# A change to a kernel

A Trainium2 kernel in raw Bass. Each change is traced through the code before it is run; then its result is given, and at the end why.

## The inputs

From the reference program:

~~~python
kernel_name = 'mk_flamingo_gated_d2_seqx_r4_3fc0b2'
~~~

The reference program's inputs, by name, type and shape:

~~~text
x: float32 [8, 112, 256]
ctx_1024: float32 [8, 375, 256]
mask_BxS_ik0: int32 [8, 112]
mask_BxS_ff1: float32 [8, 112]
mask_BxS2_ik0: int32 [8, 375]
g_xattn: float32 [2]
g_ffn: float32 [2]
L0_xattn_wq: float32 [256, 256]
L0_xattn_wk: float32 [256, 256]
L0_xattn_wv: float32 [256, 256]
L0_xattn_wo: float32 [256, 256]
L0_xattn_bq: float32 [256]
L0_xattn_bk: float32 [256]
L0_xattn_bv: float32 [256]
L0_xattn_bo: float32 [256]
L0_ffn_W: float32 [8, 256, 256]
L0_ffn_b: float32 [8, 256]
L0_ffn_Wg: float32 [8, 256]
L0_ffn_bg: float32 [8]
L1_xattn_Ws: float32 [256, 256]
L1_xattn_W: float32 [256, 256]
L1_xattn_w: float32 [256, 1]
L1_xattn_b: float32 [1, 256]
L1_xattn_Wcw: float32 [1, 256]
L1_xattn_bcw: float32 [1]
L1_xattn_Wcb: float32 [1, 256]
L1_xattn_bcb: float32 [1]
L1_ffn_mosa_router_w: float32 [256, 8]
L1_ffn_mosa_wqkv: float32 [256, 8, 192]
L1_ffn_mosa_wo: float32 [512, 256]
L1_ffn_dense_wqkv: float32 [256, 8, 192]
L1_ffn_dense_wo: float32 [512, 256]
~~~

## The kernel

This version passes the check below. Parts that the changes do not touch are left out, as marked.

~~~python
import concourse.bass as bass
from concourse import mybir
from contextlib import ExitStack
F32 = mybir.dt.float32
I32 = mybir.dt.int32
U32 = mybir.dt.uint32
ALU = mybir.AluOpType
ACT = mybir.ActivationFunctionType
AX_X = mybir.AxisListType.X
B, T, D = 8, 112, 256
TC = 375
DC = D // 128
PAIRS = B // 2
KT = 125
NKT = TC // KT
H0, DH0, PAD0 = 16, 16, 32
NE = 8
NH, HP = 8, 64
ROT = 32
KSEL = T // 8
CH = 16
NCH = -(-TC // (2 * CH))
TCP = NCH * 2 * CH
FRONT = TCP - TC
NPAIRS = B * NCH
PACK = 512
SEG = 8
POOL_ROWS = 6
RING = 4
LOWEST = -3.4028234663852886e38
MASKED = -1e30
CONST = {}
_at = 0
# ... lines 34 to 36 left out
    _at += _n
NCONST = _at
class Attention:
    def __init__(self, sem, name, bufs, tiles, nh, keys, kt, scale):
        self.tiles, self.nh, self.keys, self.kt, self.scale = tiles, nh, keys, kt, scale
        self.nkt = keys // kt
        self.ident, self.score_ps, self.probsT_ps = bufs["ident"], bufs["score_ps"], bufs["probsT_ps"]
        self.score_sb, self.probsT_sb = bufs["score_sb"], bufs["probsT_sb"]
        self.max_sb, self.sum_sb, self.recip_sb = bufs["max_sb"], bufs["sum_sb"], bufs["recip_sb"]
        self.scores_full = sem(name + "_scores_full")
        self.scores_taken = [sem(f"{name}_scores_taken{s}") for s in range(2)]
        self.max_ready = sem(name + "_max_ready")
        self.shifted = sem(name + "_shifted")
        self.exp_ready = sem(name + "_exp_ready")
        self.sum_ready = sem(name + "_sum_ready")
        self.recip_ready = sem(name + "_recip_ready")
        self.probs_ready = sem(name + "_probs_ready")
        self.probsT_full = [sem(f"{name}_probsT_full{s}") for s in range(RING)]
        self.probsT_taken = [sem(f"{name}_probsT_taken{s}") for s in range(2)]
        self.values_done = [sem(f"{name}_values_done{s}") for s in range(2)]
    def tile(self, g):
        return self.score_sb[0:T, g % RING, 0:self.nh * self.keys]
    def heads(self, g):
        return self.tile(g).rearrange("p (h k) -> p h k", h=self.nh)
    def tensor(self, pe, i, scores, values, after):
        n = self.nh * self.nkt
        def do_scores(g):
            pe.wait_ge(self.scores_taken[g % 2], i * (self.tiles // 2) + g // 2)
            scores(g, self.score_ps[g % 2]).then_inc(self.scores_full, 1)
        def do_transposes(g):
            pe.wait_ge(self.probs_ready, i * self.tiles + g + 1)
            pe.wait_ge(self.probsT_taken[g % 2], i * (self.tiles // 2) + g // 2)
            for j in range(n):
                last = pe.transpose(self.probsT_ps[g % 2][0:self.kt, j * T:(j + 1) * T],
                                    self.tile(g)[:, j * self.kt:(j + 1) * self.kt], self.ident[0:T, 0:T])
            last.then_inc(self.probsT_full[g % RING], 1)
        for g in range(RING):
            do_scores(g)
        for g in range(self.tiles):
            do_transposes(g)
            if g + RING < self.tiles:
                do_scores(g + RING)
            pe.wait_ge(self.probsT_taken[g % 2], i * (self.tiles // 2) + g // 2 + 1)
            values(g, self.probsT_sb[g % 2]).then_inc(self.values_done[g % 2], 1)
            after(g)
    def vector(self, dve, i, mask, after):
        def first(g):
            dve.wait_ge(self.scores_full, i * self.tiles + g + 1)
            dve.wait_ge(self.probsT_full[g % RING], i * (self.tiles // RING) + g // RING)
            ps = self.score_ps[g % 2][0:T, 0:self.nh * self.keys].rearrange("p (h k) -> p h k", h=self.nh)
            dve.tensor_tensor(self.heads(g), ps, mask(g), ALU.add).then_inc(self.scores_taken[g % 2], 1)
            dve.wait_ge(self.scores_taken[g % 2], i * (self.tiles // 2) + g // 2 + 1)
            dve.tensor_reduce(self.max_sb[0:T, g % RING, 0:self.nh], self.heads(g), AX_X, ALU.max)\
               .then_inc(self.max_ready, 1)
        def second(g):
            dve.wait_ge(self.exp_ready, i * self.tiles + g + 1)
            dve.tensor_reduce(self.sum_sb[0:T, g % RING, 0:self.nh], self.heads(g), AX_X, ALU.add)\
               .then_inc(self.sum_ready, 1)
            dve.wait_ge(self.sum_ready, i * self.tiles + g + 1)
            dve.reciprocal(self.recip_sb[0:T, g % RING, 0:self.nh], self.sum_sb[0:T, g % RING, 0:self.nh])\
               .then_inc(self.recip_ready, 1)
        for g in range(RING):
            first(g)
        for g in range(self.tiles):
            second(g)
            if g + RING < self.tiles:
                first(g + RING)
            after(g)
    def gpsimd(self, pool, i, before, after):
        def shift(g):
            before(g)
            pool.wait_ge(self.max_ready, i * self.tiles + g + 1)
            m = self.max_sb[0:T, g % RING, 0:self.nh].unsqueeze(2).to_broadcast([T, self.nh, self.keys])
            pool.tensor_tensor(self.heads(g), self.heads(g), m, ALU.subtract).then_inc(self.shifted, 1)
        def divide(g):
            pool.wait_ge(self.recip_ready, i * self.tiles + g + 1)
            r = self.recip_sb[0:T, g % RING, 0:self.nh].unsqueeze(2).to_broadcast([T, self.nh, self.keys])
            pool.tensor_tensor(self.heads(g), self.heads(g), r, ALU.mult).then_inc(self.probs_ready, 1)
        for g in range(RING):
            shift(g)
        for g in range(self.tiles):
            divide(g)
            if g + RING < self.tiles:
                shift(g + RING)
            after(g)
    def scalar(self, act, i, after):
        def exp(g):
            act.wait_ge(self.shifted, i * self.tiles + g + 1)
            act.activation(self.tile(g), self.tile(g), ACT.Exp, scale=self.scale).then_inc(self.exp_ready, 1)
        def take(g):
            act.wait_ge(self.probsT_full[g % RING], i * (self.tiles // RING) + g // RING + 1)
            act.wait_ge(self.values_done[g % 2], i * (self.tiles // 2) + g // 2)
            cols = self.nh * self.nkt * T
            act.activation(self.probsT_sb[g % 2][0:self.kt, 0:cols], self.probsT_ps[g % 2][0:self.kt, 0:cols],
                           ACT.Copy).then_inc(self.probsT_taken[g % 2], 1)
        for g in range(RING):
            exp(g)
        for g in range(self.tiles):
            take(g)
            if g + RING < self.tiles:
                exp(g + RING)
            after(g)
class Chain:
    def __init__(self, eng, sem, i, per, scratch=None):
        self.eng, self.sem, self.base, self.per, self.n, self.scratch = eng, sem, i * per, per, 0, scratch
    def __call__(self, ins, carry=False):
        self.n += 1
        ins.then_inc(self.sem, 1)
        self.eng.wait_ge(self.sem, self.base + self.n)
        if carry:
            self.eng.memset(self.scratch, 0.0)
    def end(self):
        assert self.n == self.per, (self.n, self.per)
def flamingo_kernel(nc, a, out):
    ctx = ExitStack()
    with ctx:
        scope = [ctx]
        def sb(name, shape, dt=F32):
            return scope[-1].enter_context(nc.sbuf_tensor(name, shape, dt))
        def stage_buffers():
            scope.append(ExitStack())
        def end_stage_buffers():
            scope.pop().close()
        sems = {}
        def sem(name):
            if name not in sems:
                sems[name] = ctx.enter_context(nc.semaphore(name))
            return sems[name]
        X = sb("X", [T, B, D])
        XN = [sb(f"XN{u}", [T, D]) for u in range(2)]
# ... lines 167 to 169 left out
        XT = [sb(f"XT{u}", [128, DC, T]) for u in range(2)]
        CT = [sb(f"CT{u}", [128, DC, TC]) for u in range(2)]
# ... lines 172 to 174 left out
        scratch = sb("scratch", [T, 1])
        var_eps = sb("var_eps", [T, 2, 2])
        ps = [ctx.enter_context(nc.psum_tensor(f"bank{n}", [128, 512], F32)) for n in range(8)]
        def const(name, rows=128):
            lo, hi = CONST[name]
            return consts[0:rows, lo:hi]
        ident = const("ident")
        att_bufs = bufs = dict(
            ident=ident, score_ps=[ps[4], ps[5]], probsT_ps=[ps[6], ps[7]],
            score_sb=sb("score_sb", [T, RING, 4 * KT]), max_sb=sb("max_sb", [T, RING, 4]),
            sum_sb=sb("sum_sb", [T, RING, 4]), recip_sb=sb("recip_sb", [T, RING, 4]),
            probsT_sb=[sb(f"probsT_sb{s}", [128, 4 * T]) for s in range(2)])
        bqk0 = sb("bqk0", [128, 2, DC])
# ... lines 188 to 201 left out
        G = [sb(f"G{u}", [T, NE]) for u in range(2)]
        GT = [sb(f"GT{u}", [NE, T]) for u in range(2)]
        Y = sb("Y", [T, D])
# ... lines 205 to 213 left out
        XNA = sb("XNA", [T, B, D])
# ... lines 215 to 232 left out
        KBD = [sb(f"KBD{u}", [128, H0 * KT]) for u in range(2)]
        V0 = [sb(f"V0{u}", [128, NKT, H0, PAD0]) for u in range(2)]
        MB = [sb(f"MB{u}", [T, TC]) for u in range(2)]
        O0 = sb("O0", [128, 4 * T])
        QBD = [sb(f"QBD{s}", [128, T]) for s in range(2)]
        end_stage_buffers()
        stage_buffers()
        FT = sb("FT", [128, DC, B * T])
        TT = sb("TT", [128, DC, B * TCP])
        H = [sb(f"H{v}", [128, DC, CH, T]) for v in range(2)]
        R = [sb(f"R{v}", [128, 4 * T]) for v in range(2)]
        RHO = sb("RHO", [T, B * TCP])
        weighed = [sb(f"weighed{u}", [T, 2, TC]) for u in range(2)]
        W = [sb(f"W{u}", [T, D]) for u in range(2)]
        soft = sb("soft", [T, 7, B])
        E = [sb(f"E{u}", [T, TC]) for u in range(2)]
# ... lines 249 to 252 left out
        RA = sb("RA", [T, 2, NH, ROT])
        RB = sb("RB", [T, 2, NH, ROT])
# ... lines 255 to 258 left out
        SC = sb("SC", [NH, B, T])
# ... lines 260 to 262 left out
        IDX = sb("IDX", [NH, B, KSEL])
        VAL = sb("VAL", [NH, B, KSEL])
        BD = sb("BD", [NH, NH, T])
        POSC = sb("POSC", [T, NH])
        GATE = sb("GATE", [T, NH])
        POSB = sb("POSB", [T, NH, T])
        OH = sb("OH", [T, NH, B, KSEL])
        OHB = sb("OHB", [T, B, NH, KSEL])
        MM = sb("MM", [T, NH, T])
        XG = sb("XG", [128, DC, NH, B, KSEL])
        CS = sb("CS", [T, NH, 2 * ROT])
        POSN = sb("POSN", [T, B])
        Z = sb("Z", [T, NH, D])
        Z2 = sb("Z2", [T, B, D])
        OHR = [sb(f"OHR{u}", [T, T]) for u in range(2)]
# ... lines 278 to 303 left out
        def link(dve, ins):
            steps["n"] += 1
            ins.then_inc(dve_step, 1)
            dve.wait_ge(dve_step, steps["n"])
        def layer_norm(dve, pair, n, taken):
            for u in range(2):
                dve.bn_stats(bn[:, u, :], X[:, bass.ds(2 * pair + u, 1), :]).then_inc(ln_step, 1)
# ... lines 311 to 314 left out
            dve.wait_ge(ln_step, n * 4 + 4)
            dve.tensor_scalar(var_eps[:, 0, :], mv[:, :, 1], 1e-5, None, ALU.add).then_inc(stats_ready, 1)
            dve.wait_ge(rstd_ready, n + 1)
            taken()
            for u in range(2):
                dve.tensor_scalar(XN[u][:, :], X[:, bass.ds(2 * pair + u, 1), :].rearrange("p o d -> p (o d)"),
                                  mv[:, u, 0:1], rstd[:, u:u + 1], ALU.subtract, ALU.mult).then_inc(xn_ready, 1)
        def layer_norm_root(pool, n):
            pool.wait_ge(stats_ready, n + 1)
            pool.tensor_tensor(rstd[:, :], var_eps[:, 0, :], var_eps[:, 1, :], ALU.pow).then_inc(rstd_ready, 1)
        def transpose_xn(pe, b, n, u, bank, full):
            pe.wait_ge(xn_ready, n + 1)
            for c in range(DC):
                last = pe.transpose(bank[:, c * T:(c + 1) * T], XN[u][:, c * 128:(c + 1) * 128], ident[0:T, 0:T])
            last.then_inc(full, 1)
        def cross0(nkt):
            nm = "x"
            keys = nkt * KT
            nh = 4 if nkt == 1 else 1
            tiles = 2 * H0 // nh
            per = tiles // 2
            att = Attention(sem, nm, att_bufs, tiles, nh, keys, KT, DH0 ** -0.5)
            kturns = 1 if nkt == 1 else DC
            AT, BT = 1 + kturns, 1 + nkt
            a_full, a_taken = sem(nm + "_a_full"), sem(nm + "_a_taken")
# ... lines 340 to 345 left out
            def sync(sp):
                for u in range(2):
                    sp.dma_start(CT[u][:, :, :], a["ctxT"][:, :, u * TC:(u + 1) * TC]).then_inc(ctx0_in[u], 16)
                with sp.Fori(1, PAIRS) as i:
                    for u in range(2):
                        sp.wait_ge(b_full, (i - 1) * (2 * BT) + (u + 1) * BT)
                        sp.dma_start(CT[u][:, :, :], a["ctxT"][:, :, bass.ds((2 * i + u) * TC, TC)])\
                          .then_inc(ctx0_in[u], 16)
            def tensor(pe):
                with pe.Fori(0, PAIRS) as i:
# ... lines 356 to 383 left out
                    def scores(g, bank):
# ... lines 385 to 397 left out
                        return pe.matmul(bank[0:T, 0:keys], QBD[g % 2][:, :], KT0[u][:, e, :],
                                         start=True, stop=True)
                    def values(g, probsT):
                        u, j = g // per, g % per
                        if j == 0:
                            pe.wait_ge(b_taken, i * (2 * BT) + (u + 1) * BT)
                            pe.wait_ge(o_taken, 2 * i + u)
                        for h in range(nh):
                            head = j * nh + h
                            r, q = PAD0 * (head % 4), head // 4
                            for k in range(nkt):
                                last = pe.matmul(ps[2][r:r + PAD0, q * T:(q + 1) * T], V0[u][0:KT, k, head, :],
                                                 probsT[0:KT, (h * nkt + k) * T:(h * nkt + k + 1) * T],
                                                 start=(k == 0), stop=(k == nkt - 1))
                        return last
                    def after(g):
                        u, j = g // per, g % per
                        if j == per - 1:
                            b = 2 * i + u
                            pe.wait_ge(o_taken, b + 1)
                            pe.wait_ge(y_taken, b)
                            for q in range(4):
                                pe.matmul(ps[3][0:T, 0:D], O0[:, q * T:(q + 1) * T], wo0[:, q, :],
                                          start=(q == 0), stop=False)
                            pe.matmul(ps[3][0:T, 0:D], const("ones")[0:1, 0:T], bo0[:, :], start=False, stop=True)\
                              .then_inc(y_full, 1)
                    att.tensor(pe, i, scores, values, after)
            def scalar(act):
                with act.Fori(0, PAIRS) as i:
                    for u in range(2):
                        at = i * (2 * AT) + u * AT
                        act.wait_ge(a_full, at + 1)
                        act.activation(XT[u][:, :, :].rearrange("p c t -> p (c t)"), ps[0][:, 0:DC * T], ACT.Copy)\
                           .then_inc(a_taken, 1)
                        for k in range(kturns):
                            act.wait_ge(a_full, at + 2 + k)
                            es = range(DC) if nkt == 1 else [k]
                            for j, e in enumerate(es):
                                last = act.activation(KT0[u][:, e, 0:keys], ps[0][:, j * keys:(j + 1) * keys],
                                                      ACT.Identity, bias=bqk0[:, 1, e:e + 1])
                            last.then_inc(a_taken, 1)
                    def after(g):
                        if g % per == per - 1:
                            b = 2 * i + g // per
                            act.wait_ge(att.values_done[g % 2], i * (tiles // 2) + g // 2 + 1)
                            act.wait_ge(y_full, b)
                            act.activation(O0[:, :], ps[2][:, 0:4 * T], ACT.Copy).then_inc(o_taken, 1)
                    att.scalar(act, i, after)
            def vector(dve):
                with dve.Fori(0, PAIRS) as i:
                    for u in range(2):
                        b = 2 * i + u
                        bt = i * (2 * BT) + u * BT
                        dve.tensor_scalar(MB[u][:, 0:keys], const("keyidx", T)[:, 0:keys],
                                          last_key[:, bass.ds(b, 1)], LOWEST, ALU.is_gt, ALU.mult)\
                           .then_inc(mask_ready, 1)
                        dve.wait_ge(b_full, bt + 1)
                        for e in range(DC):
                            last = dve.tensor_scalar(QT0[u][:, e, :], ps[1][:, e * T:(e + 1) * T],
                                                     bqk0[:, 0, e:e + 1], None, ALU.add)
                        last.then_inc(b_taken, 1)
                        for k in range(nkt):
                            dve.wait_ge(b_full, bt + 2 + k)
                            dve.tensor_tensor(V0[u][0:KT, k, :, 0:DH0],
                                              ps[1][0:KT, 0:D].rearrange("p (h d) -> p h d", h=H0),
                                              bv0[0:KT, :].rearrange("p (h d) -> p h d", h=H0), ALU.add)\
                               .then_inc(b_taken, 1)
                    def mask(g):
                        if g % per == 0:
                            dve.wait_ge(mask_ready, 2 * i + g // per + 1)
                        return MB[g // per][:, 0:keys].unsqueeze(1).to_broadcast([T, nh, keys])
                    def after(g):
                        if g % per == per - 1:
                            b = 2 * i + g // per
                            dve.wait_ge(y_full, b + 1)
                            xb = X[:, bass.ds(b, 1), :].rearrange("p o d -> p (o d)")
                            dve.scalar_tensor_tensor(xb, ps[3][0:T, 0:D], tanh_gates[:, 0:1], xb,
                                                     ALU.mult, ALU.add).then_inc(y_taken, 1)
                        if g == per - 1:
                            layer_norm(dve, (i + 1) & (PAIRS - 1), i + 1,
                                       lambda: dve.wait_ge(a_full, i * (2 * AT) + AT + 1))
                    att.vector(dve, i, mask, after)
            def gpsimd(pool):
                with pool.Fori(0, PAIRS) as i:
                    for u in range(2):
                        pool.wait_ge(a_taken, i * (2 * AT) + (u + 1) * AT)
                        if nkt > 1:
                            continue
                        for e in range(DC):
                            k = KT0[u][:, e, 0:KT].unsqueeze(1).to_broadcast([128, 8, KT])
                            m = const("headmask").unsqueeze(2).to_broadcast([128, 8, KT])
                            last = pool.tensor_tensor(
                                KBD[u][:, e * 8 * KT:(e + 1) * 8 * KT].rearrange("p (h k) -> p h k", h=8), k, m, ALU.mult)
                        last.then_inc(kbd_ready, 1)
                    def before(g):
                        if nkt == 1:
                            return
                        u, head = g // per, g % per
                        if head == 0:
                            pool.wait_ge(b_taken, i * (2 * BT) + u * BT + 1)
                        pool.wait_ge(att.scores_taken[g % 2], i * (tiles // 2) + g // 2)
                        pool.tensor_tensor(QBD[g % 2][:, :], QT0[u][:, head // 8, :],
                                           const("headmask")[:, head % 8:head % 8 + 1].to_broadcast([128, T]), ALU.mult)\
                            .then_inc(qbd_ready, 1)
                    def after(g):
                        if g == per - 1:
                            layer_norm_root(pool, i + 1)
                    att.gpsimd(pool, i, before, after)
# ... lines 506 to 601 left out
        def experts_gpsimd(pool):
            with pool.Fori(0, PAIRS) as i:
                layer_norm_root(pool, PAIRS + i + 1)
# ... lines 605 to 677 left out
        def steps_loop(eng, pair, last=None):
            pairs = eng.value_load(pairs_of[0:1, 0:1], min_val=0, max_val=NPAIRS)
            with eng.If(pairs > 0):
                pair(0, True)
            with eng.Fori(0, NPAIRS // SEG) as g:
                with eng.If(pairs > g * SEG + 1):
                    with eng.Fori(0, SEG) as k:
                        with eng.If(pairs > g * SEG + k + 1):
                            pair((g * SEG + k + 1).with_bounds(min_val=1, max_val=NPAIRS - 1), False)
            if last is not None:
                final = eng.value_load(pairs_of[0:1, 1:2], min_val=0, max_val=NPAIRS - 1)
                with eng.If(pairs > 0):
                    last(final + 1)
        def pair_at(eng, j):
            entry = eng.value_load(steps_of[0:1, bass.ds(j, 1)], min_val=0, max_val=B * PACK - 1)
            batch = entry >> PACK.bit_length() - 1
            row = entry & (PACK - 1)
            return ((row + batch * TCP).with_bounds(min_val=0, max_val=B * TCP - 2 * CH),
                    (batch * T).with_bounds(min_val=0, max_val=(B - 1) * T))
# ... lines 697 to 736 left out
            def back(j, v):
                pe.wait_ge(c_r_taken, 2 * j + v - 1)
                pe.wait_ge(c_rho, 2 * j + v - 1)
                for k in range(4):
                    last = pe.transpose(ps[6 + v][0:T, k * 128:(k + 1) * 128], R[v][:, k * T:(k + 1) * T], ident)
                last.then_inc(c_rT_full, 1)
            def pair(j, first):
                for v in range(2):
                    for e in range(DC):
                        if not first and v == 0:
                            back(j, e)
                        pe.wait_ge(c_tanh, 4 * j + 2 * v + e + 1)
                        for q in range(4):
                            last = pe.matmul(ps[4 + v][32 * q:32 * q + 32, 0:4 * T], w1_rep[:, e, :],
                                             H[v][:, e, 4 * q:4 * q + 4, :].rearrange("p k t -> p (k t)"),
                                             start=(e == 0), stop=(e == DC - 1))
                        last.then_inc(c_dotted, 1)
# ... lines 754 to 779 left out
            def take(j, v):
                act.wait_ge(c_dotted, 4 * j + 2 * v - 2)
                act.activation(R[v][:, :], ps[4 + v][:, 0:4 * T], ACT.Copy).then_inc(c_r_taken, 1)
            def pair(j, first):
                for v in range(2):
                    for e in range(DC):
                        if not first and v == 0:
                            take(j, e)
                        act.wait_ge(c_added_v, 4 * j + 2 * v + e + 1)
                        act.wait_ge(c_added_p, 4 * j + 2 * v + e + 1)
                        h = H[v][:, e, :, :].rearrange("p k t -> p (k t)")
                        act.activation(h, h, ACT.Tanh).then_inc(c_tanh, 1)
# ... lines 792 to 802 left out
        def add_halves(eng, j, first, lo, n, done):
            at, features = pair_at(eng, j)
            for v in range(2):
                for e in range(DC):
                    if not first:
                        eng.wait_ge(c_dotted, 4 * j + 2 * v + e - 3)
                    t = TT[:, e, bass.ds(at + v * CH + lo, n)].unsqueeze(2).to_broadcast([128, n, T])
                    f = FT[:, e, bass.ds(features, T)].unsqueeze(1).to_broadcast([128, n, T])
                    eng.tensor_tensor(H[v][:, e, lo:lo + n, :], t, f, ALU.add).then_inc(done, 1)
        def additive_vector(dve):
            dve.wait_ge(c_padded, 3)
            def project(i, end):
# ... lines 815 to 824 left out
                if not end:
                    layer_norm(dve, i + 1, 2 * PAIRS + i + 1,
                               lambda: (dve.wait_ge(c_a_full, 2 * i + 2), dve.wait_ge(c_kept, 2 * i + 2)))
            with dve.Fori(0, PAIRS - 1) as i:
                project(i, False)
# ... lines 830 to 832 left out
            for e in range(DC):
                dve.wait_ge(c_t_taken[e], B)
            dve.memset(scratch[:, :], 0.0).then_inc(c_rho, 2)
            def keep(j):
                at, _ = pair_at(dve, j - 1)
                for v in range(2):
                    r = RHO[:, bass.ds(at + v * CH, CH)].rearrange("p (q k) -> p k q", q=4)
                    dve.wait_ge(c_rT_full, 2 * j + v - 1)
                    dve.tensor_tensor(r, ps[6 + v][0:T, :].rearrange("p (k q r) -> p k q r", k=4, q=4)[:, :, :, 0],
                                      r, ALU.add).then_inc(c_rho, 1)
            def pair(j, first):
                add_halves(dve, j, first, 0, CH - POOL_ROWS, c_added_v)
                if not first:
                    keep(j)
# ... lines 847 to 849 left out
            rho = RHO[:, :].rearrange("p (b k) -> p b k", b=B)[:, :, FRONT:TCP]
            dve.tensor_reduce(soft[:, 0, :], rho, AX_X, ALU.max, negate=True).then_inc(c_neg_max, 1)
            with dve.Fori(0, PAIRS) as i:
                for u in range(2):
# ... lines 854 to 883 left out
            update(0)
            layer_norm(dve, 0, 3 * PAIRS, lambda: dve.wait_ge(c_a_full, B))
            with dve.Fori(1, PAIRS) as i:
                update(i)
# ... lines 888 to 892 left out
            def keep_xn(i):
                for u in range(2):
                    b = 2 * i + u
                    pool.wait_ge(xn_ready, 4 * PAIRS + b + 1)
                    pool.tensor_copy(XNA[:, bass.ds(b, 1), :].rearrange("p o d -> p (o d)"), XN[u][:, :]).then_inc(c_kept, 1)
# ... lines 898 to 904 left out
            steps_loop(pool, lambda j, first: add_halves(pool, j, first, CH - POOL_ROWS, POOL_ROWS, c_added_p))
            layer_norm_root(pool, 3 * PAIRS)
        PER1 = 2
        dense = Attention(sem, "d", att_bufs, 2 * PER1, 4, T, T, HP ** -0.5)
        d_a_full, d_a_taken = sem("d_a_full"), sem("d_a_taken")
        d_q_full, d_q_taken = sem("d_q_full"), sem("d_q_taken")
        d_v_full, d_v_taken = sem("d_v_full"), sem("d_v_taken")
# ... lines 912 to 916 left out
        def rotate(eng, qk, cos, sin, step, base, done):
            h = ROT // 2
            ins = eng.tensor_tensor(RA[:, :, :, :], qk[:, :, :, 0:ROT], cos, ALU.mult)
            ins.then_inc(step, 1)
            for r in range(2):
                eng.tensor_tensor(RB[:, :, :, r * h:(r + 1) * h], qk[:, :, :, (1 - r) * h:(2 - r) * h],
                                  sin[:, :, :, r * h:(r + 1) * h], ALU.mult).then_inc(step, 1)
            eng.wait_ge(step, base + 3)
            eng.tensor_tensor(qk[:, :, :, 0:ROT], RA[:, :, :, :], RB[:, :, :, :], ALU.add).then_inc(done, 1)
        def transpose_qk(pe, qk, full, taken, at):
            for k in range(2):
                pe.wait_ge(taken, at + k)
                for q in range(4):
                    last = pe.transpose(ps[0][:, q * T:(q + 1) * T],
                                        qk[:, k, 2 * q:2 * q + 2, :].rearrange("p h d -> p (h d)"), ident[0:T, 0:T])
                last.then_inc(full, 1)
        def take_qk(act, qt, kbd, full, taken, at):
            act.wait_ge(full, at + 1)
            act.activation(qt[:, :, :].rearrange("p q t -> p (q t)"), ps[0][:, 0:4 * T], ACT.Copy).then_inc(taken, 1)
            act.wait_ge(full, at + 2)
            for k in range(2):
                last = act.activation(kbd[64 * k:64 * k + 64, :, k * T:(k + 1) * T],
                                      ps[0][64 * k:64 * k + 64, 0:4 * T].rearrange("p (q t) -> p q t", q=4), ACT.Copy)
            last.then_inc(taken, 1)
        def pair_scores(pe, bank, qt, kbd, first, n):
            for k in range(n):
                last = pe.matmul(bank[0:T, k * 2 * T:(k + 1) * 2 * T], qt[:, first + k, :], kbd[:, first + k, :],
                                 start=True, stop=True)
            return last
        def pair_values(pe, v, probsT, first, n):
            for k in range(n):
                head = first + k
                r = 64 * (head % 2)
                last = pe.matmul(ps[3][r:r + 64, (head // 2) * T:(head // 2 + 1) * T], v[:, head * HP:(head + 1) * HP],
                                 probsT[0:T, k * T:(k + 1) * T], start=True, stop=True)
            return last
        def dense_tensor(pe):
            pe.wait_ge(weights_d_in, 16 * 5)
            with pe.Fori(0, PAIRS) as i:
# ... lines 956 to 978 left out
                def scores(g, bank):
                    u, j = g // PER1, g % PER1
                    if j == 0:
                        pe.wait_ge(d_a_taken, 3 * (2 * i + u) + 3)
                    return pair_scores(pe, bank, QT1[u], KBD1[u], 2 * j, 2)
                def values(g, probsT):
                    u, j = g // PER1, g % PER1
                    if j == 0:
                        pe.wait_ge(d_o_taken, 2 * i + u)
                    return pair_values(pe, V1[u], probsT, 4 * j, 4)
                def after(g):
                    u, j = g // PER1, g % PER1
                    if j == PER1 - 1:
                        b = 2 * i + u
                        pe.wait_ge(d_o_taken, b + 1)
                        pe.wait_ge(x_updated, 3 * B + b)
                        pe.wait_ge(d_v_taken, 4 * i + 4)
                        for q in range(4):
                            last = pe.matmul(ps[2][0:T, 0:D], O1[:, q * T:(q + 1) * T], wo1[:, q, :],
                                             start=(q == 0), stop=(q == 3))
                        last.then_inc(d_y_full, 1)
                dense.tensor(pe, i, scores, values, after)
        def dense_scalar(act):
            act.wait_ge(d_zeroed, 2)
            with act.Fori(0, PAIRS) as i:
                for u in range(2):
# ... lines 1005 to 1012 left out
                    take_qk(act, QT1[u], KBD1[u], d_a_full, d_a_taken, 3 * b + 1)
                def after(g):
                    if g % PER1 == PER1 - 1:
                        b = 2 * i + g // PER1
                        act.wait_ge(dense.values_done[g % 2], i * PER1 + g // 2 + 1)
                        act.wait_ge(d_y_full, b)
                        act.activation(O1[:, :], ps[3][:, 0:4 * T], ACT.Copy).then_inc(d_o_taken, 1)
                dense.scalar(act, i, after)
        def dense_vector(dve):
            with dve.Fori(0, PAIRS) as i:
# ... lines 1023 to 1026 left out
                    dve.wait_ge(d_v_full, 2 * b + 2)
                    dve.tensor_copy(SC[:, bass.ds(b, 1), :].rearrange("p o t -> p (o t)"), ps[2][0:NH, 0:T])\
                       .then_inc(d_v_taken, 1)
                def mask(g):
                    return const("causal", T).unsqueeze(1).to_broadcast([T, 4, T])
                def after(g):
                    if g % PER1 == PER1 - 1:
                        b = 2 * i + g // PER1
                        dve.wait_ge(d_y_full, b + 1)
                        xb = X[:, bass.ds(b, 1), :].rearrange("p o d -> p (o d)")
                        dve.scalar_tensor_tensor(xb, ps[2][0:T, 0:D], tanh_gates[:, 3:4], xb, ALU.mult, ALU.add)\
                           .then_inc(x_updated, 1)
                    if g == 0:
                        layer_norm(dve, (i + 1) & (PAIRS - 1), 3 * PAIRS + i + 1,
                                   lambda: (dve.wait_ge(d_a_full, 6 * i + 6), dve.wait_ge(d_kept, 2 * i + 2)))
                dense.vector(dve, i, mask, after)
        def dense_gpsimd(pool):
# ... lines 1044 to 1048 left out
            with pool.Fori(0, PAIRS) as i:
                for u in range(2):
# ... lines 1051 to 1054 left out
                    rotate(pool, QK1[u][:, :, :, :], cos, sin, d_rope_step, 3 * b, d_roped)
                def after(g):
                    if g == 0:
                        layer_norm_root(pool, 3 * PAIRS + i + 1)
                dense.gpsimd(pool, i, lambda g: None, after)
        mosa = Attention(sem, "d", att_bufs, dense.tiles, NH // RING, T, T, HP ** -0.5)
        assert mosa.tiles == RING
        o_step = sem("o_step")
        o_picked, o_cols_full = sem("o_picked"), sem("o_cols_full")
# ... lines 1064 to 1077 left out
        z_rows = nc.dram_tensor("z_rows", (T, NH, D), F32, kind="Internal").ap()
        def mosa_sync(sp):
            sp.wait_ge(o_z_taken, NH)
            sp.dma_start(z_rows, Z[:, :, :]).then_inc(o_z_out, 16)
            sp.wait_ge(o_z_out, 16)
            by_head = z_rows.rearrange("(b j) n d -> n j b d", b=B)
            for n in range(NH):
                sp.dma_start(Z2[n * KSEL:(n + 1) * KSEL, :, :], by_head[n]).then_inc(o_z_in, 16)
            with sp.Fori(0, B) as b:
                sp.wait_ge(x_updated, 4 * B + b + 1)
                sp.dma_start(out[bass.ds(b, 1), :, :].rearrange("o t d -> t (o d)"),
                             X[:, bass.ds(b, 1), :].rearrange("p o d -> p (o d)")).then_inc(stored, 16)
            sp.wait_ge(stored, 16 * B)
# ... lines 1091 to 1157 left out
        def mosa_scalar(act):
            act.wait_ge(o_halved, 1)
            act.activation(GATE[:, :], GATE[:, :], ACT.Tanh).then_inc(o_gate, 1)
            for k in range(2):
                act.wait_ge(o_pos_full, k + 1)
                act.activation(POSB[:, 4 * k:4 * k + 4, :].rearrange("p n r -> p (n r)"), ps[4 + k][0:T, 0:4 * T],
                               ACT.Copy).then_inc(o_pos_taken, 1)
            act.wait_ge(o_cs_full, 1)
            act.activation(CS[:, :, :].rearrange("p n r -> p (n r)"), ps[6][0:T, :], ACT.Copy).then_inc(o_cs_taken, 1)
            for turn in range(4):
                c, half = turn // 2, turn % 2
# ... lines 1169 to 1172 left out
            for turn in range(4):
# ... lines 1174 to 1177 left out
                act.activation(V1[0][:, 2 * turn * HP:(2 * turn + 2) * HP].rearrange("p (n d) -> p n d", n=2),
                               src[:, :, 2, :], ACT.Copy).then_inc(o_qkv_taken, 1)
            take_qk(act, QT1[0], KBD1[0], o_a_full, o_a_taken, 0)
            mosa.scalar(act, PAIRS, lambda g: None)
            for s in range(2):
                act.wait_ge(mosa.values_done[s], (PAIRS + 1) * RING // 2)
            act.activation(O1[:, :], ps[3][:, 0:4 * T], ACT.Copy).then_inc(o_o_taken, 1)
        def mosa_vector(dve):
            chain = Chain(dve, o_step, 0, 0, scratch[:, :])
            dve.wait_ge(d_v_taken, 2 * B)
            dve.memset(scratch[:, :], 0.0)
            def each(step):
                for b in range(B):
                    last = step(b)
                chain(last)
# ... lines 1193 to 1219 left out
            dve.wait_ge(o_pn_full, 1)
            dve.tensor_copy(POSN[:, :], ps[7][0:T, 0:B]).then_inc(o_pn_taken, 1)
            dve.wait_ge(o_mask, 1)
            mosa.vector(dve, PAIRS, lambda g: MM[:, 2 * g:2 * g + 2, :], lambda g: None)
            dve.wait_ge(o_gate, 1)
            chain(dve.tensor_scalar(GATE[:, :], GATE[:, :], 0.5, 0.5, ALU.mult, ALU.add))
            for turn in range(4):
# ... lines 1227 to 1244 left out
        def mosa_gpsimd(pool):
            pool.wait_ge(o_cs_taken, 1)
            pool.wait_ge(o_qkv_taken, 4)
            cos = CS[:, :, 0:ROT].unsqueeze(1).to_broadcast([T, 2, NH, ROT])
            sin = CS[:, :, ROT:2 * ROT].unsqueeze(1).to_broadcast([T, 2, NH, ROT])
            rotate(pool, QK1[0][:, :, :, :], cos, sin, o_rope_step, 0, o_roped)
            mosa.gpsimd(pool, PAIRS, lambda g: None, lambda g: None)
        narrow, wide = cross0(1), cross0(NKT)
        SYNC, PE_, ACT_, DVE_, POOL_ = range(5)
        def cross0_on(eng, which):
            eng.wait_ge(wide_set, 1)
            flag = eng.value_load(wide_i[0:1, 0:1], min_val=0, max_val=2)
            with eng.If(flag == 0):
                narrow[which](eng)
            with eng.Else():
                wide[which](eng)
        block = ctx.enter_context(nc.Block())
        @block.sync
        def _(sp):
# ... lines 1264 to 1266 left out
            for w, name in ((wq0, "wqT0"), (wk0, "wkT0"), (wv0, "wvT0"), (wo0, "woT0")):
                sp.dma_start(w[:, :, :], a[name]).then_inc(weights0_in, 16)
            sp.dma_start(bqk0[:, :, :], a["bqk0"]).then_inc(weights0_in, 16)
            sp.dma_start(bv0[:, :], a["bv0"].partition_broadcast(128)).then_inc(weights0_in, 16)
            sp.dma_start(bo0[:, :], a["bo0"].partition_broadcast(1)).then_inc(weights0_in, 16)
# ... lines 1272 to 1290 left out
        def _(pe):
            pe.wait_ge(consts_in, 16)
            pe.wait_ge(bnd_ready, 1)
            pe.matmul(ps[3][0:T, 0:B], const("tri", T), bnd_f[:, :], start=True, stop=True).then_inc(last_key_full, 1)
            pe.wait_ge(wide_ready, 1)
            pe.transpose(ps[3][0:1, 0:T], wide_col[:, :], ident[0:T, 0:T]).then_inc(wide_full, 1)
# ... lines 1297 to 1304 left out
        def _(act):
            act.wait_ge(small_in, 32)
            act.activation(tanh_gates[:, :], gates[:, :], ACT.Tanh).then_inc(tanh_ready, 1)
            act.wait_ge(weights0_in, 16 * 7)
            cross0_on(act, ACT_)
            experts_scalar(act)
            additive_scalar(act)
            dense_scalar(act)
            mosa_scalar(act)
# ... lines 1314 to 1338 left out
        def _(pool):
            pool.memset(zeros[:, :], 0.0)
            for u in range(2):
                last = pool.memset(V0[u][:, :, :, :], 0.0)
            last.then_inc(zeroed, 1)
            layer_norm_root(pool, 0)
            pool.wait_ge(consts_in, 16)
            cross0_on(pool, POOL_)
            experts_gpsimd(pool)
            additive_gpsimd(pool)
            dense_gpsimd(pool)
            mosa_gpsimd(pool)
# ... lines 1351 to 1353 left out
    def rows(w):
        return np.ascontiguousarray(w.reshape(w.shape[0] // 128, 128, -1).transpose(1, 0, 2))
# ... lines 1356 to 1392 left out
    def put(name, v):
        lo, hi = CONST[name]
        c[:v.shape[0], lo:hi] = v
# ... lines 1396 to 1413 left out
def kernel(**inputs):
# ... lines 1415 to 1419 left out
    for name, v in layout(inputs).items():
        v = np.ascontiguousarray(v)
        arrays["in_" + name] = v
        args[name] = nc.dram_tensor("in_" + name, v.shape, mybir.dt.from_np(v.dtype), kind="ExternalInput").ap()
    out = nc.dram_tensor("out", (B, T, D), F32, kind="ExternalOutput").ap()
# ... lines 1425 to 1428 left out
~~~

## The check

Each version is built for the chip and then run in the instruction-level simulator with its race detector on. The run must end, and the outputs must be finite and agree with the reference within bounds. A version can fail by a data race, a semaphore race, a deadlock, NaN or inf, wrong values, a read of memory that it has not written, or a refusal by the build. The simulator fills memory that was never written with NaN and refuses most reads of bytes that still belong to an earlier tile.

## Change 1, to the kernel above

~~~diff
--- before.py
+++ after.py
@@ -27,6 +27,7 @@
 SEG = 8
 POOL_ROWS = 6
 RING = 4
+AHEAD = 3
 LOWEST = -3.4028234663852886e38
 MASKED = -1e30
 CONST = {}
@@ -37,18 +38,17 @@
     _at += _n
 NCONST = _at
 class Attention:
-    def __init__(self, sem, name, bufs, tiles, nh, keys, kt, scale):
-        self.tiles, self.nh, self.keys, self.kt, self.scale = tiles, nh, keys, kt, scale
+    def __init__(self, sem, name, bufs, tiles, nh, keys, kt):
+        self.tiles, self.nh, self.keys, self.kt = tiles, nh, keys, kt
         self.nkt = keys // kt
         self.ident, self.score_ps, self.probsT_ps = bufs["ident"], bufs["score_ps"], bufs["probsT_ps"]
         self.score_sb, self.probsT_sb = bufs["score_sb"], bufs["probsT_sb"]
         self.max_sb, self.sum_sb, self.recip_sb = bufs["max_sb"], bufs["sum_sb"], bufs["recip_sb"]
+        self.scratch = bufs["scratch"]
         self.scores_full = sem(name + "_scores_full")
         self.scores_taken = [sem(f"{name}_scores_taken{s}") for s in range(2)]
         self.max_ready = sem(name + "_max_ready")
-        self.shifted = sem(name + "_shifted")
         self.exp_ready = sem(name + "_exp_ready")
-        self.sum_ready = sem(name + "_sum_ready")
         self.recip_ready = sem(name + "_recip_ready")
         self.probs_ready = sem(name + "_probs_ready")
         self.probsT_full = [sem(f"{name}_probsT_full{s}") for s in range(RING)]
@@ -70,72 +70,83 @@
                 last = pe.transpose(self.probsT_ps[g % 2][0:self.kt, j * T:(j + 1) * T],
                                     self.tile(g)[:, j * self.kt:(j + 1) * self.kt], self.ident[0:T, 0:T])
             last.then_inc(self.probsT_full[g % RING], 1)
-        for g in range(RING):
+        def do_values(g):
+            pe.wait_ge(self.probsT_taken[g % 2], i * (self.tiles // 2) + g // 2 + 1)
+            values(g, self.probsT_sb[g % 2]).then_inc(self.values_done[g % 2], 1)
+        for g in range(AHEAD):
             do_scores(g)
         for g in range(self.tiles):
+            if g + AHEAD < self.tiles:
+                do_scores(g + AHEAD)
             do_transposes(g)
-            if g + RING < self.tiles:
-                do_scores(g + RING)
-            pe.wait_ge(self.probsT_taken[g % 2], i * (self.tiles // 2) + g // 2 + 1)
-            values(g, self.probsT_sb[g % 2]).then_inc(self.values_done[g % 2], 1)
-            after(g)
+            if g > 0:
+                do_values(g - 1)
+            if g > 1:
+                after(g - 2)
+        after(self.tiles - 2)
+        do_values(self.tiles - 1)
+        after(self.tiles - 1)
     def vector(self, dve, i, mask, after):
         def first(g):
             dve.wait_ge(self.scores_full, i * self.tiles + g + 1)
             dve.wait_ge(self.probsT_full[g % RING], i * (self.tiles // RING) + g // RING)
-            ps = self.score_ps[g % 2][0:T, 0:self.nh * self.keys].rearrange("p (h k) -> p h k", h=self.nh)
-            dve.tensor_tensor(self.heads(g), ps, mask(g), ALU.add).then_inc(self.scores_taken[g % 2], 1)
+            mask(g, None)
+            dve.memset(self.scratch, 0.0)
+            for h in range(self.nh):
+                last = dve.tensor_tensor_reduce(
+                    self.heads(g)[:, h, :], self.score_ps[g % 2][0:T, h * self.keys:(h + 1) * self.keys], mask(g, h),
+                    1.0, LOWEST, ALU.add, ALU.max, self.max_sb[0:T, g % RING, h:h + 1])
+            last.then_inc(self.scores_taken[g % 2], 1)
             dve.wait_ge(self.scores_taken[g % 2], i * (self.tiles // 2) + g // 2 + 1)
-            dve.tensor_reduce(self.max_sb[0:T, g % RING, 0:self.nh], self.heads(g), AX_X, ALU.max)\
-               .then_inc(self.max_ready, 1)
+            m = self.max_sb[0:T, g % RING, 0:self.nh]
+            dve.tensor_scalar(m, m, -1.0, None, ALU.mult).then_inc(self.max_ready, 1)
         def second(g):
             dve.wait_ge(self.exp_ready, i * self.tiles + g + 1)
-            dve.tensor_reduce(self.sum_sb[0:T, g % RING, 0:self.nh], self.heads(g), AX_X, ALU.add)\
-               .then_inc(self.sum_ready, 1)
-            dve.wait_ge(self.sum_ready, i * self.tiles + g + 1)
             dve.reciprocal(self.recip_sb[0:T, g % RING, 0:self.nh], self.sum_sb[0:T, g % RING, 0:self.nh])\
                .then_inc(self.recip_ready, 1)
-        for g in range(RING):
+        for g in range(AHEAD):
             first(g)
         for g in range(self.tiles):
             second(g)
-            if g + RING < self.tiles:
-                first(g + RING)
-            after(g)
+            if g + AHEAD < self.tiles:
+                first(g + AHEAD)
+            if g > 1:
+                after(g - 2)
+        after(self.tiles - 2)
+        after(self.tiles - 1)
     def gpsimd(self, pool, i, before, after):
-        def shift(g):
+        for g in range(AHEAD):
             before(g)
-            pool.wait_ge(self.max_ready, i * self.tiles + g + 1)
-            m = self.max_sb[0:T, g % RING, 0:self.nh].unsqueeze(2).to_broadcast([T, self.nh, self.keys])
-            pool.tensor_tensor(self.heads(g), self.heads(g), m, ALU.subtract).then_inc(self.shifted, 1)
-        def divide(g):
+        for g in range(self.tiles):
             pool.wait_ge(self.recip_ready, i * self.tiles + g + 1)
             r = self.recip_sb[0:T, g % RING, 0:self.nh].unsqueeze(2).to_broadcast([T, self.nh, self.keys])
             pool.tensor_tensor(self.heads(g), self.heads(g), r, ALU.mult).then_inc(self.probs_ready, 1)
-        for g in range(RING):
-            shift(g)
-        for g in range(self.tiles):
-            divide(g)
-            if g + RING < self.tiles:
-                shift(g + RING)
+            if g + AHEAD < self.tiles:
+                before(g + AHEAD)
             after(g)
     def scalar(self, act, i, after):
         def exp(g):
-            act.wait_ge(self.shifted, i * self.tiles + g + 1)
-            act.activation(self.tile(g), self.tile(g), ACT.Exp, scale=self.scale).then_inc(self.exp_ready, 1)
+            act.wait_ge(self.max_ready, i * self.tiles + g + 1)
+            for h in range(self.nh):
+                last = act.activation(self.heads(g)[:, h, :], self.heads(g)[:, h, :], ACT.Exp,
+                                      bias=self.max_sb[0:T, g % RING, h:h + 1],
+                                      accum_out=self.sum_sb[0:T, g % RING, h:h + 1])
+            last.then_inc(self.exp_ready, 1)
         def take(g):
             act.wait_ge(self.probsT_full[g % RING], i * (self.tiles // RING) + g // RING + 1)
             act.wait_ge(self.values_done[g % 2], i * (self.tiles // 2) + g // 2)
             cols = self.nh * self.nkt * T
             act.activation(self.probsT_sb[g % 2][0:self.kt, 0:cols], self.probsT_ps[g % 2][0:self.kt, 0:cols],
                            ACT.Copy).then_inc(self.probsT_taken[g % 2], 1)
-        for g in range(RING):
+        for g in range(AHEAD):
             exp(g)
         for g in range(self.tiles):
             take(g)
-            if g + RING < self.tiles:
-                exp(g + RING)
-            after(g)
+            if g + AHEAD < self.tiles:
+                exp(g + AHEAD)
+            if g > 0:
+                after(g - 1)
+        after(self.tiles - 1)
 class Chain:
     def __init__(self, eng, sem, i, per, scratch=None):
         self.eng, self.sem, self.base, self.per, self.n, self.scratch = eng, sem, i * per, per, 0, scratch
@@ -179,7 +190,7 @@
             lo, hi = CONST[name]
             return consts[0:rows, lo:hi]
         ident = const("ident")
-        att_bufs = bufs = dict(
+        att_bufs = bufs = dict(scratch=scratch[:, :],
             ident=ident, score_ps=[ps[4], ps[5]], probsT_ps=[ps[6], ps[7]],
             score_sb=sb("score_sb", [T, RING, 4 * KT]), max_sb=sb("max_sb", [T, RING, 4]),
             sum_sb=sb("sum_sb", [T, RING, 4]), recip_sb=sb("recip_sb", [T, RING, 4]),
@@ -333,7 +344,7 @@
             nh = 4 if nkt == 1 else 1
             tiles = 2 * H0 // nh
             per = tiles // 2
-            att = Attention(sem, nm, att_bufs, tiles, nh, keys, KT, DH0 ** -0.5)
+            att = Attention(sem, nm, att_bufs, tiles, nh, keys, KT)
             kturns = 1 if nkt == 1 else DC
             AT, BT = 1 + kturns, 1 + nkt
             a_full, a_taken = sem(nm + "_a_full"), sem(nm + "_a_taken")
@@ -454,7 +465,7 @@
                         dve.wait_ge(b_full, bt + 1)
                         for e in range(DC):
                             last = dve.tensor_scalar(QT0[u][:, e, :], ps[1][:, e * T:(e + 1) * T],
-                                                     bqk0[:, 0, e:e + 1], None, ALU.add)
+                                                     bqk0[:, 0, e:e + 1], DH0 ** -0.5, ALU.add, ALU.mult)
                         last.then_inc(b_taken, 1)
                         for k in range(nkt):
                             dve.wait_ge(b_full, bt + 2 + k)
@@ -462,10 +473,10 @@
                                               ps[1][0:KT, 0:D].rearrange("p (h d) -> p h d", h=H0),
                                               bv0[0:KT, :].rearrange("p (h d) -> p h d", h=H0), ALU.add)\
                                .then_inc(b_taken, 1)
-                    def mask(g):
-                        if g % per == 0:
+                    def mask(g, h):
+                        if h is None and g % per == 0:
                             dve.wait_ge(mask_ready, 2 * i + g // per + 1)
-                        return MB[g // per][:, 0:keys].unsqueeze(1).to_broadcast([T, nh, keys])
+                        return MB[g // per][:, 0:keys]
                     def after(g):
                         if g % per == per - 1:
                             b = 2 * i + g // per
@@ -905,7 +916,7 @@
             steps_loop(pool, lambda j, first: add_halves(pool, j, first, CH - POOL_ROWS, POOL_ROWS, c_added_p))
             layer_norm_root(pool, 3 * PAIRS)
         PER1 = 2
-        dense = Attention(sem, "d", att_bufs, 2 * PER1, 4, T, T, HP ** -0.5)
+        dense = Attention(sem, "d", att_bufs, 2 * PER1, 4, T, T)
         d_a_full, d_a_taken = sem("d_a_full"), sem("d_a_taken")
         d_q_full, d_q_taken = sem("d_q_full"), sem("d_q_taken")
         d_v_full, d_v_taken = sem("d_v_full"), sem("d_v_taken")
@@ -932,7 +943,8 @@
                 last.then_inc(full, 1)
         def take_qk(act, qt, kbd, full, taken, at):
             act.wait_ge(full, at + 1)
-            act.activation(qt[:, :, :].rearrange("p q t -> p (q t)"), ps[0][:, 0:4 * T], ACT.Copy).then_inc(taken, 1)
+            act.activation(qt[:, :, :].rearrange("p q t -> p (q t)"), ps[0][:, 0:4 * T], ACT.Copy, scale=HP ** -0.5)\
+               .then_inc(taken, 1)
             act.wait_ge(full, at + 2)
             for k in range(2):
                 last = act.activation(kbd[64 * k:64 * k + 64, :, k * T:(k + 1) * T],
@@ -1027,8 +1039,8 @@
                     dve.wait_ge(d_v_full, 2 * b + 2)
                     dve.tensor_copy(SC[:, bass.ds(b, 1), :].rearrange("p o t -> p (o t)"), ps[2][0:NH, 0:T])\
                        .then_inc(d_v_taken, 1)
-                def mask(g):
-                    return const("causal", T).unsqueeze(1).to_broadcast([T, 4, T])
+                def mask(g, h):
+                    return const("causal", T)
                 def after(g):
                     if g % PER1 == PER1 - 1:
                         b = 2 * i + g // PER1
@@ -1057,7 +1069,7 @@
                     if g == 0:
                         layer_norm_root(pool, 3 * PAIRS + i + 1)
                 dense.gpsimd(pool, i, lambda g: None, after)
-        mosa = Attention(sem, "d", att_bufs, dense.tiles, NH // RING, T, T, HP ** -0.5)
+        mosa = Attention(sem, "d", att_bufs, dense.tiles, NH // RING, T, T)
         assert mosa.tiles == RING
         o_step = sem("o_step")
         o_picked, o_cols_full = sem("o_picked"), sem("o_cols_full")
@@ -1220,7 +1232,7 @@
             dve.wait_ge(o_pn_full, 1)
             dve.tensor_copy(POSN[:, :], ps[7][0:T, 0:B]).then_inc(o_pn_taken, 1)
             dve.wait_ge(o_mask, 1)
-            mosa.vector(dve, PAIRS, lambda g: MM[:, 2 * g:2 * g + 2, :], lambda g: None)
+            mosa.vector(dve, PAIRS, lambda g, h: None if h is None else MM[:, 2 * g + h, :], lambda g: None)
             dve.wait_ge(o_gate, 1)
             chain(dve.tensor_scalar(GATE[:, :], GATE[:, :], 0.5, 0.5, ALU.mult, ALU.add))
             for turn in range(4):
~~~

### Trace

1. The diff, hunk by hunk.
   - `AHEAD = 3` is new beside `RING = 4`.
   - `Attention.__init__` drops `scale`, `shifted` and `sum_ready`, and gains `scratch`.
   - `tensor`: three score tiles ahead; values lag by one tile, `after` by two.
   - `vector.first`: `scratch` memset, a `tensor_tensor_reduce` per head from `score_ps[g%2]` into `score_sb` and `max_sb`, then a negation in place.
   - `vector.second`: the sum is dropped, the reciprocal stays. `after` lags by two.
   - `gpsimd`: the shift is gone; `before` and the divide stay; `after(g)` still follows divide g at once.
   - `scalar`: exp per head with bias `max_sb` and `accum_out` `sum_sb`; `after` lags by one.
   - `att_bufs` gains `scratch`.
   - The constructors of `cross0`, `dense` and `mosa` lose the scale; `QT0` and `take_qk` take it instead.
   - The three masks become `mask(g, h)`.

2. Scaling. Previously exp(scale·(s+m−max)). Now `QT0` is (q+bias)·DH0^-0.5 and `take_qk` multiplies only the first copy, q, by HP^-0.5. `mosa_scalar` also calls `take_qk`, so dense and mosa are both covered. Masks are no longer scaled, but `LOWEST` still drives exp to 0. A fully masked row has max `LOWEST`, bias +FLT_MAX and x+bias near 0: uniform, as before. No overflow.

3. New operands. The reduce reads one PSUM and one SBUF tensor; the Trainium skill's PSUM page allows VectorE one PSUM tensor input. ACT's bias is a [T,1] fp32 column in SBUF, legal. `scratch` is allocated before `att_bufs`. Space does not grow. The mask for mosa, `MM[:, 2 * g + h, :]`, gives head indices 0 to 7 for g=0..3, h=0..1.

4. Does exp read `max_sb` before it is negated? `max_ready` is attached to the negating `tensor_scalar`, which follows a wait on `scores_taken` incremented by the last head. `sum_sb` is written by ACT and `exp_ready` follows the last head; the reciprocal waits on it. Ring slot g%4 is reused by `first(g+4)` only after `probsT_full[g%RING]`, which follows the divide. These close.

5. Dense order, tiles=4. PE: S0 S1 S2, S3 T0, T1 V0, T2 V1 after0, T3 V2 after1, after2, V3, after3. V2 waits `d_o_taken` ≥ 2i+1, which ACT gives in its after(1), following take(2); that needs T2 and V1, both already issued. DVE's layer norm sits in `after(0)` and runs after second(2); Pool waits for it after divide 0. second(2) needs exp(2), which ACT issues up front and which no longer depends on Pool. No `y_full` wait precedes it for g=0. It closes.

6. Cross attention, narrow: tiles=8, per=4, i=0. Question: what does each engine need around g=3, where `after` has work on all four engines?
   - Pool's loop: divide 0, 1, 2, 3, then `after(3)`, since `g == per - 1`: `layer_norm_root(pool, i + 1)`, which begins `pool.wait_ge(stats_ready, n + 1)` with n=1, so `stats_ready` ≥ 2. Divide 4 is behind that wait. `probs_ready` therefore stands at 4.
   - `stats_ready` is incremented by DVE's `layer_norm`. Its initial turn, n=0, accounts for 1; the second comes from the call with `i + 1` in DVE's cross `after`.

7. DVE: first 0,1,2; second0 first3; second1 first4; second2 first5 after0; second3 first6 after1; second4 first7 after2; second5 after3. Can it get to after3? first7 needs `probsT_full[3]` ≥ 1, thus T3, thus divide 3: done. It also needs S7, which PE issues at g=4 before T4. second5 needs exp5, which ACT issues after take2, and T2 and V0 are available. So DVE reaches `after(3)`.

8. Inside DVE's `after(3)` the first block runs, since 3 % 4 == 3: `dve.wait_ge(y_full, b + 1)`, with b=0, so `y_full` ≥ 1. Only after the X update comes `if g == per - 1: layer_norm(...)`. So `stats_ready` 2 lies behind `y_full` 1.

9. Who gives `y_full` 1? PE's `after(3)`, by the matmul with `bo0`. PE: S0 S1 S2; S3 T0; S4 T1 V0; S5 T2 V1 after0; S6 T3 V2 after1; g=4: S7, T4, V3, after2; g=5: T5, V4, after3. So T4 and T5 come before `after(3)`. `do_transposes(4)` starts with `pe.wait_ge(self.probs_ready, i * self.tiles + g + 1)`, that is 5.
   `probs_ready` 5 is Pool's divide 4, which is held behind `stats_ready` 2.

10. The circle: PE at T4 waits `probs_ready` 5; Pool waits `stats_ready` 2 before divide 4; DVE waits `y_full` 1 before `layer_norm`; PE gives `y_full` only after T5. Could another increment break it? `probs_ready` comes only from Pool's divides, `y_full` from the one matmul, `stats_ready` from `layer_norm`, whose left-out lines lie between the stats and that increment. None can.
    In the code before, PE ran T3, V3 and `after(3)` in the same trip, so `y_full` 1 needed only divide 3, and the circle was open.

11. Wide, tiles=32, per=16: Pool stops in `after(15)` before divide 16; PE's `after(15)` runs at g=17 after T16 and T17; DVE's `after(15)` again waits `y_full` before the layer norm. A circle there too, closed already at S19, which waits `qbd_ready` for Pool's `before(19)` behind `after(15)`, so the choice at run time does not matter.

12. Weighing. Scaling, masks and ring reuse hold on the printed lines. The cross attention stops in its first pair on every schedule, before any output is stored. A builder refusal of the reduce form is not indicated. The forecast is a deadlock over `probs_ready`, `stats_ready` and `y_full`.

Verdict before the run: it deadlocks (chance of passing: 3 in 100).

### Result

The version deadlocked.

~~~text
DeadlockException: Deadlock detected!
simulate(): machine quiescent with 6 timeline(s) still parked — deadlock:
  Core 0: PE waits for PL, PL waits for DVE, DVE waits for PE.
  The program has branches, so an instruction said to be still to come may never run.
  Core 0: PE is stuck at I-417 (EventSemaphore, just before kernel.py:70): x_probs_ready (Sem233) is 4 and must be >= 5. PL I-4576 (TensorTensor, kernel.py:123) adds 1 on each pass of its loop, and PL is stuck in that loop at I-4592; 39 more instructions would add to it.
  Core 0: PL is stuck at I-4592 (TensorTensor, kernel.py:335): stats_ready (Sem122) is 1 and must be >= 2. DVE I-2948 (TensorScalarPtr, kernel.py:327) would add 1, but comes 13 instructions after I-5286, where DVE is stuck; 5 more instructions would add to it.
  Core 0: DVE is stuck at I-5286 (FusedRegOps, just before kernel.py:485): x_y_full (Sem248) is 0 and must be >= 1. PE I-450 (Matmult, kernel.py:433) would add 1, but comes 26 instructions after I-417, where PE is stuck; 3 more instructions would add to it.
  Core 0: ACT is stuck at I-1858 (EventSemaphore, just before kernel.py:139): x_probsT_full0 (Sem234) is 1 and must be >= 2. PE I-362 (Matmult, kernel.py:70) adds 1 on each pass of its loop, and PE is stuck in that loop at I-417; 9 more instructions would add to it.
  Core 0: SP is stuck at I-5213 (FusedRegOps, just before kernel.py:363): x_b_full (Sem244) is 4 and must be >= 6. PE I-304 (Matmult, kernel.py:376) adds 1 on each pass of its loop, and PE is stuck in that loop at I-417; 11 more instructions would add to it.
~~~

## Trying a fix

Step 10 of the trace found this fault. The message ties to it: PE lacks `x_probs_ready` 5, PL lacks `stats_ready` 2, DVE lacks `x_y_full` 1. The slip is that Pool's `after(g)` kept no lag, while PE and DVE now run theirs two tiles late; Pool needs the same lag.

~~~diff
--- before.py
+++ after.py
@@ -124,5 +124,8 @@
             if g + AHEAD < self.tiles:
                 before(g + AHEAD)
-            after(g)
+            if g > 1:
+                after(g - 2)
+        after(self.tiles - 2)
+        after(self.tiles - 1)
     def scalar(self, act, i, after):
         def exp(g):
~~~

In the narrow form Pool now does divides 4 and 5 before its `after(3)`, so PE reaches T5, V4 and `y_full` 1, and DVE then gives `stats_ready` 2. The wide form gains divide 17 and `before(20)` likewise. Dense runs its root after divide 2, which needs only `second(2)`. Counts and space do not move. The risk left is a race or a wrong value in later stages that the deadlock hid. Chance of passing: 86 in 100.

The patched version passed the check.

The run confirms the forecast for the narrow branch: it ends with no race or wrong value behind the deadlock. The patch cures the fault and keeps the change whole. Lag two is the smallest that lets transpose 5 precede Pool's `after(3)`; the dense layer, by step 5, did not need it. The wide branch is proven by neither run, and the patched version was not run on a chip. The code shows no other place to mend.

## Why change 1 failed

A wait inside a callback blocks everything queued behind it on that engine, so it may come only after the work which the awaited engine still needs from this one. Here that work is the divides that feed the transposes ahead of PE's `after`.

In the kernel before, PE ran `after(3)` right behind transpose 3 and values 3, so Pool's immediate wait was harmless. A chip would hang too: the semaphore waits in the code cannot be met.

The trace in hindsight. The forecast was right. Steps 6 to 10 decided it, and they hold: Pool's `after(3)` precedes divide 4, while PE's `after(3)` follows transposes 4 and 5.

Step 5 stands on the printed lines: in the dense layer DVE reaches the layer norm in `after(0)` with no `y_full` wait, and what it needs first asks no divide of the same pair. The lines that give `d_a_full` and `d_kept`, for which that layer norm also waits, are left out, so this part of step 5 rests on lines not shown. The failing run stops before the dense layer. The patched version passes through it, but with Pool's `after` lagged there too, so the order that step 5 traced is not tested.

Step 11's wide branch is not run: PE waits for `x_probs_ready` of 5, the narrow count. Steps 2 to 4 on scaling, masks and ring reuse agree with the pass of the patched version, as far as the narrow branch and the later layers use them. Step 10 relied on left-out lines in `layer_norm`; the message agrees with it: the instruction that it names as adding to `stats_ready` is behind the place where DVE is stuck. It counts five more without naming them, and the pass of the patched version shows that the order alone was at fault.

To carry over. When a software pipeline delays a callback on some engines, list the waits inside that callback on every engine and check that no engine left at the old place blocks work that the delayed engines need first.
